# A change to a kernel

A Trainium2 kernel in raw Bass. Each change is traced through the code before it is run; then its result is given, and at the end why.

## The inputs

From the reference program:

~~~python
kernel_name = 'mk_macaron_d1_jaxref_r8_a5b7fc'
~~~

The reference program's inputs, by name, type and shape:

~~~text
L0_attn_x: float32 [1, 1024, 256]
L0_attn_Wq: float32 [256, 256]
L0_attn_Wk: float32 [256, 256]
L0_attn_Wv: float32 [256, 256]
L0_attn_Wo: float32 [256, 256]
L0_attn_norm_w: float32 [256]
L0_ffn_gate_w: float32 [16, 256]
L0_ffn_sgate_w: float32 [1, 256]
L0_ffn_w13: float32 [16, 352, 256]
L0_ffn_w2: float32 [16, 256, 176]
L0_ffn_shared_gate_up_w: float32 [1408, 256]
L0_ffn_shared_down_w: float32 [256, 704]
~~~

## The kernel

This version passes the check below. Parts that the changes do not touch are left out, as marked.

~~~python
import math
from contextlib import ExitStack
import numpy as np
import concourse.bass as bass
from concourse import mybir
F32 = mybir.dt.float32
F32R = mybir.dt.float32r
I32 = mybir.dt.int32
ALU = mybir.AluOpType
ACT = mybir.ActivationFunctionType
AX = mybir.AxisListType
P = 128
N = 1024
D = 256
KD = D // P
NT = N // P
HALF = 512
# ... lines 18 to 35 stand in the diff
NX, NY = 6, 4
ZR = 4
ZEROS = (NA - 1) * (NT + 1) + 1
# ... lines 39 to 48 stand in the diff
    a = a.unsqueeze(axis)
    shape = list(a.shape)
    shape[axis] = n
    return a.broadcast_to(shape)
def macaron(nc, x, w13, w2a, w2b, wsh1, wsh2, wgate, wkqv, woT, normw, consts, iconsts, out):
    ctx = ExitStack()
    def sb(name, shape, dt=F32):
        return ctx.enter_context(nc.sbuf_tensor(name, shape, dt))
    def sem(name):
        return ctx.enter_context(nc.semaphore(name))
    with ctx:
        ps = ctx.enter_context(nc.psum_tensor("ps", [P, 8, HALF], F32))
        slots_dram = nc.dram_tensor("slots", [SLOTS, ROW], F32, kind="Internal").ap()
        sums_dram = [[nc.dram_tensor(f"sums{f}_{a}", [N + P, D], F32, kind="Internal").ap() for a in range(NA)]
                     for f in range(2)]
        cst = sb("cst", [P, C_ALL])
        ics = sb("ics", [P, I_ALL], I32)
        X = sb("X", [P, NT, D])
        XR = sb("XR", [P, NT, ROW])
        XT = sb("XT", [P, KD, N])
        WH = sb("WH", [P, NE, KD, 2 * FE], F32R)
# ... lines 70 to 92 left out
        WS2 = sb("WS2", [P, NJ, D])
        WG = sb("WG", [P, KD, NC])
        WA = aside(KD, 3 * D)
        WO = aside(NH, D)
        nw = sb("nw", [P, NH])
# ... lines 98 to 103 stand in the diff
        st6 = sb("st6", [P, NT, 6])
        mv = sb("mv", [P, NT, 2])
        lnv = sb("lnv", [P, NT])
        rstd = sb("rstd", [P, NT])
        lg = sb("lg", [P, NT, NE])
        ex = sb("ex", [P, NT, NE])
        pr = sb("pr", [P, NT, NE])
        m8 = sb("m8", [P, NT, 8])
        t1 = sb("t1", [P, NT])
        t2 = sb("t2", [P, NT])
# ... lines 114 to 120 stand in the diff
        low = sb("low", [P, NE])
        high = sb("high", [P, NE])
        pos = sb("pos", [P, NT, TOPK], I32)
        cmp = sb("cmp", [P, TL, NE])
        v1 = sb("v1", [P, TL])
# ... lines 126 to 131 stand in the diff
                with nc.sbuf_tensor("ht", [P, 2, D], F32R) as ht_all:
                    with nc.sbuf_tensor("hl", [P, 2, D], F32R) as hl_all:
# ... lines 134 to 136 left out
        AR_HM = 4 * HALF + 2 * FE
        AR_YS = AR_HM + 2 * HM
        ar = sb("ar", [P, AR_YS + ZR * ROW])
        def area(at, n):
            return ar[:, at:at + n]
# ... lines 142 to 148 stand in the diff
        blank = area(AR_YS, ZR * ROW)
        back = aside(8 * (NA - 1), D)
        acb = [back[:, 4 * i:4 * i + 4, :].rearrange("p (a t) n -> p a t n", a=NA - 1) for i in range(NT // 2)]
        A = area(0, 2 * N).rearrange("p (h n) -> p h n", h=NH)
# ... lines 153 to 155 left out
        V = back[:, 0:NT, :]
# ... lines 157 to 160 left out
        U = [area(AR_YS + i * NH * P, NH * P).rearrange("p (h n) -> p h n", h=NH) for i in range(2)]
        ST = [aside(NH, P) for _ in range(3)]
        lf, ls, lm, G = (area(4 * HALF + i * NH * NT, NH * NT).rearrange("p (h t) -> p h t", h=NH) for i in range(4))
        SM = [aside(NH * P) for _ in range(3)]
        OT = [aside(NH, P) for _ in range(4)]
        Os = [cmp[:, p * 16:(p + 1) * 16, :].rearrange("p t e -> p (t e)").rearrange("p (h n) -> p h n", h=NH) for p in range(2)]
        rl = sb("rl", [P, NT])
        rr = sb("rr", [P, NT])
# ... lines 169 to 176 stand in the diff
        dump_no = ics[:, I_DUMP:I_DUMP + TL]
        s_x = [sem(f"s_x{q}") for q in range(4)]
        s_cst, s_ics, s_wg, s_ws, s_ws2, s_w2, s_wa, s_wo, s_fill, s_zero, s_zero2, s_init, s_out = (
            sem(n) for n in "s_cst s_ics s_wg s_ws s_ws2 s_w2 s_wa s_wo s_fill s_zero s_zero2 s_init s_out".split())
        s_we = [sem(f"s_we{q}") for q in range(NE // 4)]
        s_wh, s_wl, s_xl = (sem(n) for n in "s_wh s_wl s_xl".split())
# ... lines 183 to 190 stand in the diff
            sem(n) for n in "s_tx s_xtc s_l1 s_sil s_hma s_hm s_ht s_htc s_hl s_l2 s_y".split())
        s_sum = [sem(f"s_sum{a}") for a in range(NA)]
        s_acb = [sem(f"s_acb{i}") for i in range(NT // 2)]
        s_back, s_xa, s_xb, s_xu = sem("s_back"), sem("s_xa"), sem("s_xb"), sem("s_xu")
        a_kp, a_qp, a_sk, a_s2, a_sq, a_q, a_wo = (sem("a_" + n) for n in "kp qp sk s2 sq q wo".split())
        a_steps, a_L, a_K, a_A, a_e = (sem("a_" + n) for n in "steps L K A e".split())
# ... lines 197 to 202 left out
                eng.wait_ge(s, v)
        def half(h):
# ... lines 205 to 210 stand in the diff
            return (t % 2, 6 + t % 2, 3)[c]
        B_KT, B_SC, B_KV, B_Y = 4, 5, 6, 7
        def rates_to(c, t):
            return NT // 2 * c + (t // 2 + 1 if c < 2 else t + 1)
        def ups(f, u):
            return (NJ - 1) * (2 * f + u // NJ) + min(u % NJ + 1, NJ - 1)
# ... lines 217 to 222 left out
        def _(sp):
# ... lines 224 to 227 left out
            sp.dma_start(cst[:, :], consts).then_inc(s_cst, 16)
            sp.dma_start(WG[:, :, :], wgate).then_inc(s_wg, 16)
            load_x(2)
            load_x(3)
            sp.dma_start(ics[:, :], iconsts).then_inc(s_ics, 16)
# ... lines 233 to 242 stand in the diff
                sp.dma_start(WR[:, e:e + 4, :, :], w13[e:e + 4].rearrange("e k p n -> p e k n")).then_inc(s_we[e // 4], 16)
            sp.wait_ge(s_w2z, 2)
# ... lines 245 to 250 stand in the diff
                sp.dma_start(rows, spread(blank[:, 0:3 * D], 1, (NT + 1) // 3)).then_inc(s_zero, 16)
            def meanwhile(i):
                if i < ZEROS:
                    a, t = divmod(i + NT, NT + 1)
                    sp.dma_start(sums_dram[1][a][tok(t), :], zeros[:, 0:D]).then_inc(s_zero2, 16)
            for f in range(2):
                if f == 1:
                    sp.wait_ge(s_xu, NT)
# ... lines 259 to 273 stand in the diff
                    sp.wait_ge(s_sum[a], 16 * turns_of(a) * (f + 1))
                for q in range(NT // 2):
                    for a in range(LATE):
                        rows = sums_dram[f][a][0:N, :].rearrange("(p t) n -> p t n", p=P)[:, 2 * q:2 * q + 2, :]
                        sp.dma_start(acb[q][:, a, :, :], rows).then_inc(s_acb[q], 16)
# ... lines 279 to 290 left out
        def _(pe):
            def keep_warm(n, bank):
                for _ in range(n):
                    pe.matmul(ps[:, bank, :], warm[:, 0:P], warm[:, :], start=True, stop=True)
            def turned(c, t):
                pe.wait_ge(s_xn, NT * c + t + 1)
                wait(pe, s_xc, NT * c + t - (1 if c < 2 else 0))
                for k in range(KD):
                    mm = pe.transpose(ps[:, t_bank(c, t), k * P:(k + 1) * P], XR[:, t, k * P:(k + 1) * P], ident)
                mm.then_inc(s_tp, 1)
            def logits(f, t):
# ... lines 302 to 314 stand in the diff
                    pe.wait_ge(s_ws, 32)
                if u == 2:
                    pe.wait_ge(s_ws2, 32)
                wait(pe, s_uh, UNITS * f + u - 1)
                last = j == NJ - 1
                for k in range(KD):
                    mm = pe.matmul(ps[:, 4 + u % 2, :], WS1[:, k, 2 * j, :], XT[:, k, half(h)],
                                   start=k == 0, stop=k == KD - 1)
                mm.then_inc(s_ug, 1)
                if not last:
                    for k in range(KD):
                        mm = pe.matmul(ps[:, 6 + u % 2, :], WS1[:, k, 2 * j + 1, :], XT[:, k, half(h)],
                                       start=k == 0, stop=k == KD - 1)
                    mm.then_inc(s_uu, 1)
            def unit_out(f, u):
                h, j = u // NJ, u % NJ
# ... lines 331 to 340 stand in the diff
                    mm = pe.matmul(ps[:, 2 * h + i // 2, i % 2 * D:(i % 2 + 1) * D], Hs[u % 2][rows, tok(i)], WS2[rows, j, :],
                                   start=first and i % 2 == 0, stop=done, skip_group_check=True)
                mm.then_inc(s_u2, 1)
            def slot_turn(f, i):
                pe.wait_ge(s_xs[i % NX], 16 * (len(range(i % NX, TL, NX)) * f + i // NX + 1))
# ... lines 346 to 349 left out
                for k in range(KD):
                    mm = pe.transpose(ps[:, i % 2, k * P:(k + 1) * P], xs[i % NX][:, k * P:(k + 1) * P], ident)
                mm.then_inc(s_tx, 1)
            def slot_in(f, i, e):
                if i == 0:
# ... lines 355 to 361 stand in the diff
                for k in range(KD):
                    token = xt[i % 2][:, k * P:(k + 1) * P]
                    pe.matmul(to, token, WH[:, bass.ds(e, 1), k, :].rearrange("p a n -> p (a n)"), start=k == 0, stop=False)
                    pe.matmul(to, token, WL[:, bass.ds(e, 1), k, :].rearrange("p a n -> p (a n)"), start=False, stop=False)
                pe.wait_ge(s_xl, TL * f + i + 1)
                for k in range(KD):
                    mm = pe.matmul(to, xl[i % 2][:, k * P:(k + 1) * P], WH[:, bass.ds(e, 1), k, :].rearrange("p a n -> p (a n)"),
# ... lines 369 to 376 left out
            def slot_out(f, i, e):
# ... lines 378 to 395 left out
                pe.matmul(to, lo[:, P:2 * P], W2B[:, bass.ds(e, 1), :].rearrange("p a n -> p (a n)"), start=False, stop=True).then_inc(s_l2, 1)
            def expert(i):
                return nc.values_load(tab[0:1, i:i + 1], engines=[mybir.EngineType.PE], min_val=0, max_val=NE - 1,
                                      skip_runtime_bounds_check_because="a count of tiles, held at the last expert's number")
            def ffn(f):
# ... lines 401 to 419 stand in the diff
                e[0] = expert(0)
                slot_turn(f, 0)
                keep_warm(8, 6)
                for i in range(TL + 2):
                    if i < TL:
                        slot_in(f, i, e[i])
                    if i + 1 < TL:
                        e[i + 1] = expert(i + 1)
                        slot_turn(f, i + 1)
                    if 1 <= i <= TL:
# ... lines 430 to 437 stand in the diff
            def attention():
                def project(h, e, cols, bank, done):
                    for k in range(KD):
                        mm = pe.matmul(ps[:, bank + 2 * h + e, :], WA[:, k, cols + e * P:cols + (e + 1) * P], XT[:, k, half(h)],
# ... lines 442 to 504 left out
                def product(t):
# ... lines 506 to 512 left out
                    for k in range(NH):
# ... lines 514 to 519 stand in the diff
                        kv(i - 1)
# ... lines 521 to 530 left out
                    if 5 <= i < NT + 5:
                        turned(2, i - 5)
                    if i >= 6:
                        logits(1, i - 6)
                    if i >= NT + 1:
                        keep_warm(3, B_SC)
            pe.wait_ge(s_set, 1)
            keep_warm(6, 3)
            ffn(0)
            attention()
            ffn(1)
        @block.scalar
        def _(act):
            chain = [0]
            def rates(c, t, n):
                some = slice(t, t + n)
# ... lines 547 to 550 left out
            def copied(c, t):
                act.wait_ge(s_tp, NT * c + t + 1)
                src = ps[:, t_bank(c, t), 0:D].rearrange("p (k n) -> p k n", k=KD)
                act.activation(XT[:, :, tok(t)], src, ACT.Copy).then_inc(s_xc, 1)
            def norm(c):
                rates(c, 0, 2)
# ... lines 557 to 572 stand in the diff
                rows = slice(0, LAST if u % NJ == NJ - 1 else P)
                act.activation(Sg[u % 2][rows, :], ps[rows, 4 + u % 2, :], ACT.Silu).then_inc(s_usi, 1)
            def slots(f):
                def turned(i):
                    act.wait_ge(s_tx, TL * f + i + 1)
                    wait(act, s_l1, TL * f + i - 1)
                    act.activation(xt[i % 2], ps[:, i % 2, 0:D], ACT.Copy).then_inc(s_xtc, 1)
# ... lines 580 to 606 left out
            def part2(u):
                some = PARTED2.get(u, (0, 0))
                for e in range(*some):
                    if e == 0:
                        act.wait_ge(s_w2q, 32)
                    wait(act, s_w2d, e - 1)
# ... lines 613 to 619 stand in the diff
            def part(u):
                for e in range(*PARTED.get(u, (0, 0))):
                    if e % 4 == 0:
                        act.wait_ge(s_we[e // 4], 16)
                    act.activation(WH[:, e, :, :], WR[:, e, :, :], ACT.Copy).then_inc(s_wh, 1)
# ... lines 625 to 638 stand in the diff
                for h in range(2):
                    for e in range(NH):
                        act.wait_ge(a_kp, 2 * h + e + 1)
                        act.activation(A[:, e, half(h)], ps[:, 2 * h + e, :], ACT.Sigmoid).then_inc(a_sk, 1)
# ... lines 643 to 701 left out
                step(2)
# ... lines 703 to 708 stand in the diff
            act.preload_act_table_set("natural_log_exp_and_others")
            attention()
            ffn(1)
        @block.gpsimd
# ... lines 713 to 721 stand in the diff
                            in_=XR[:, t, :], in_offset=None).then_inc(s_disp, 16)
                    if f == 1 and t in (2, 5):
                        pool.wait_ge(s_disp, 16 * TOPK * (NT * f + t + 1))
            def gather_sums(f):
                pool.wait_ge((s_zero, s_zero2)[f], 16 * (NA, ZEROS)[f])
                pool.wait_ge(s_init, 16 * (f + 1))
                for i in range(TL):
                    a = TABLE[i]
                    pool.wait_ge(s_y, TL * f + i + 1)
                    wait(pool, s_sum[a], 16 * (turns_of(a) * f + turns_of(a, i)))
# ... lines 732 to 737 stand in the diff
                    pool.memset(SM[a][:, :], 0.0).then_inc(a_steps, 1)
# ... lines 739 to 776 left out
        def _(dve):
            chain = [0]
            def link(ins):
                chain[0] += 1
                ins.then_inc(s_chain, 1)
                dve.wait_ge(s_chain, chain[0])
            def experts(a):
                return spread(a, 2, NE)
            def stats(c, t):
# ... lines 786 to 793 left out
                link(dve.bn_stats(st6[:, t, :], X[:, t, :]))
                dve.bn_aggr(mv[:, t, :], st6[:, t, :]).then_inc(s_mv, 1)
            def scale(c, t):
# ... lines 797 to 811 stand in the diff
                    dve.wait_ge(s_uu, ups(f, u))
                wait(dve, s_u2, UNITS * f + u - 1)
                if u % NJ < NJ - 1:
                    ins = dve.tensor_tensor(Hs[u % 2], ps[:, 6 + u % 2, :], Sg[u % 2], ALU.mult)
                else:
                    ins = dve.tensor_tensor(Hs[u % 2][0:LAST, :], ps[LAST:P, 4 + u % 2, :], Sg[u % 2][0:LAST, :], ALU.mult)
                ins.then_inc(s_uh, 1)
            def part(f, u):
                for e in range(*PARTED.get(u, (0, 0))):
                    if f == 0:
                        dve.wait_ge(s_wh, e + 1)
                    elif e % 4 == 0:
                        dve.wait_ge(s_we[e // 4], 32)
                    dve.tensor_tensor(WL[:, e, :, :], WR[:, e, :, :], WH[:, e, :, :].bitcast(F32), ALU.subtract).then_inc(s_wl, 1)
            def part2(f, u):
                if f == 0:
                    for e in range(*PARTED2.get(u, (0, 0))):
# ... lines 829 to 835 stand in the diff
                        elif e == 0:
                            dve.wait_ge(s_w2, 32)
                        some = slice(e, e + W2_STEP)
                        dve.tensor_tensor(W2L[:, some, :], W2R[:, some, :], W2H[:, some, :].bitcast(F32), ALU.subtract).then_inc(s_w2l, 1)
            def shared_sum(t):
                dve.scalar_tensor_tensor(X[:, t, :], ps[:, t // 2, t % 2 * D:(t % 2 + 1) * D], gate[:, t:t + 1],
                                         X[:, t, :], ALU.mult, ALU.add).then_inc(s_xsh, 1)
            def shared_sums(f, h, units):
# ... lines 844 to 895 stand in the diff
                    link(dve.tensor_reduce(to, cmp[:, :, :], AX.X, ALU.add))
                if f > 0:
# ... lines 898 to 903 stand in the diff
                dve.tensor_tensor(valid[:, :], v1[:, :], v2[:, :], ALU.subtract).then_inc(s_tab, 1)
            def slots(f):
                def expert(i):
                    return nc.values_load(tab[0:1, i:i + 1], engines=[mybir.EngineType.DVE], min_val=0, max_val=NE - 1,
                                          skip_runtime_bounds_check_because="a count of tiles, held at the last expert's number")
                def hidden(i, e):
                    dve.wait_ge(s_xs[i % NX], 16 * (len(range(i % NX, TL, NX)) * f + i // NX + 1))
                    row = xs[i % NX]
# ... lines 912 to 919 left out
                def turned(i):
                    dve.wait_ge(s_htc, TL * f + i + 1)
                    wait(dve, s_l2, TL * f + i - 1)
                    dve.tensor_tensor(hl[i % 2], ps[:, 6 + i % 2, 0:2 * P], ht[i % 2].bitcast(F32), ALU.subtract).then_inc(s_hl, 1)
# ... lines 924 to 943 left out
            def combine(f, t):
                done = s_xa if f == 0 else s_xb
                if f == 1:
                    dve.wait_ge(s_back, 32)
                    dve.wait_ge(s_acb[t // 2], 32 * LATE)
                    for a in range(LATE):
                        wait(dve, s_xb, LATE * t + a if a > 0 else 0)
                        dve.tensor_tensor(X[:, t, :], X[:, t, :], acb[t // 2][:, a, t % 2, :], ALU.add).then_inc(s_xb, 1)
                if t >= NT // 2:
                    dve.wait_ge(s_u2, UNITS * (f + 1))
# ... lines 954 to 976 stand in the diff
                numbers()
                for h in range(2):
                    dve.wait_ge(a_s2, 2 * h + 2)
                    dve.tensor_scalar(K[:, :, half(h)], E1[:, :, half(h)], -1.0, 1.0, ALU.mult, ALU.add).then_inc(a_K, 1)
# ... lines 981 to 1028 left out
                for i in range(NT + 4):
# ... lines 1030 to 1037 left out
                        values(i + 2)
                    if 3 <= i < NT + 3:
# ... lines 1040 to 1045 stand in the diff
            dve.memset(ones[:, :], 1.0)
            dve.memset(eps_ln[:, :], LN_EPS)
# ... lines 1048 to 1062 stand in the diff
    def tiles(w):
        return np.ascontiguousarray(w.reshape(-1, P, w.shape[1]).transpose(1, 0, 2))
# ... lines 1065 to 1069 left out
    s, t = np.arange(P)[:, None], np.arange(P)[None, :]
    tri = (s <= t).astype(np.float32)
    c = np.zeros((P, C_ALL), np.float32)
    c[:, C_ID:C_ID + P] = np.eye(P)
# ... lines 1074 to 1081 stand in the diff
    ic[:, I_TOK:I_TOK + NT] = s * NT + np.arange(NT)
    ic[:, I_DUMP:I_DUMP + TL] = N + s
    return {
        "x": tiles(a["L0_attn_x"][0]),
# ... lines 1086 to 1107 left out
~~~

## The check

Each version is built for the chip and then run in the instruction-level simulator with its race detector on. The run must end, and the outputs must be finite and agree with the reference within bounds. A version can fail by a data race, a semaphore race, a deadlock, NaN or inf, wrong values, a read of memory that it has not written, or a refusal by the build. The simulator fills memory that was never written with NaN and refuses most reads of bytes that still belong to an earlier tile.

## Change 1, to the kernel above

~~~diff
--- before.py
+++ after.py
@@ -18,18 +18,19 @@
 NE, TOPK = 16, 4
 FE, FS = 176, 704
 KE = FE // 2
-PARTED = {3: (0, 3), 4: (3, 6), 5: (6, 9), 6: (9, 13), 7: (13, NE)}
+PARTED = {2: (0, 4), 3: (4, 8), 4: (8, 12), 5: (12, NE)}
 FA, RB = P, P // 2
 FB = FE - FA
 W2_STEP = 4
-PARTED2 = {8: (0, 8), 9: (8, NE)}
+PARTED2 = {6: (0, 8), 7: (8, NE)}
 HM = FA + 2 * RB
 NC = NE + 1
 CH = 64
 NH = 2
 LN_EPS, RMS_EPS = 1e-5, 1e-6
 TL = (TOPK * N + NE * (P - 1)) // P
-SLOTS = TL * P
+CAP = N + P
+SLOTS = NE * CAP + P
 R_CF, R_ID, ROW = D, D + NE, D + NE + 4
 NA = 3
 TABLE = [i % NA for i in range(TL)]
@@ -39,10 +40,14 @@
 NJ = 6
 LAST = FS - (NJ - 1) * P
 UNITS = 2 * NJ
-FRONT = UNITS - 1
+FRONT = (9, 8)
+HT = NT // 2
 SHARED = NT + NT // 2
-C_ID, C_TRI, C_LE, C_SE, C_ST, C_SLOT, C_TILE = 0, 128, 384, 512, 640, 768, 768 + TL
-C_ALL = C_TILE + TL
+C_ID, C_TRI, C_LE, C_SE, C_ST, C_SLOT = 0, 128, 384, 512, 512 + HT * NE, 512 + 2 * HT * NE
+C_TILE = C_SLOT + TL
+C_BASE = C_TILE + TL
+C_ALL = C_BASE + NE
+RK = 256
 I_TOK, I_DUMP = 0, NT
 I_ALL = NT + TL
 def spread(a, axis, n):
@@ -98,6 +103,7 @@
         eps_ln = sb("eps_ln", [P, 1])
         eps_rms = sb("eps_rms", [P, 1])
         one = sb("one", [P, 1])
+        mark = sb("mark", [P, 1])
         ones = sb("ones", [P, P])
         zeros = sb("zeros", [P, ROW])
         warm = sb("warm", [P, HALF], mybir.dt.bfloat16)
@@ -114,7 +120,7 @@
         sgt = sb("sgt", [P, NT])
         gate = sb("gate", [P, NT])
         gt = sb("gt", [P, NT, NE])
-        upto = sb("upto", [P, NE, NT])
+        upto = [sb(f"upto{h}", [P, NE, HT]) for h in range(2)]
         ti = sb("ti", [P, NE], I32)
         tf = sb("tf", [P, NE])
         cum = sb("cum", [P, NE])
@@ -126,6 +132,8 @@
         v2 = sb("v2", [P, TL])
         valid = sb("valid", [P, TL], I32)
         tab = sb("tab", [P, TL], I32)
+        first_row = sb("first_row", [P, TL], I32)
+        last_row = sb("last_row", [P, NE], I32)
         idx = sb("idx", [P, TL], I32)
         with nc.sbuf_tensor("xt", [P, 2, D], F32R) as xt_all:
             with nc.sbuf_tensor("xl", [P, 2, D], F32R) as xl_all:
@@ -142,7 +150,7 @@
         Sg = [area(h * HALF, HALF) for h in range(2)]
         Hs = [area((2 + h) * HALF, HALF) for h in range(2)]
         sg = [area(4 * HALF + h * FE, FE) for h in range(2)]
-        eq, ce = (area(4 * HALF + 2 * FE - (2 - i) * NT * NE, NT * NE).rearrange("p (t e) -> p t e", e=NE) for i in range(2))
+        eq, ce, by_e = (area(4 * HALF + 2 * FE - (3 - i) * HT * NE, HT * NE).rearrange("p (t e) -> p t e", e=NE) for i in range(3))
         hm = [area(AR_HM + h * HM, HM) for h in range(2)]
         xs = [XR[:, i, :] for i in range(NX)]
         ys = [area(AR_YS + i * D, D) for i in range(NY)]
@@ -169,8 +177,9 @@
         ident = cst[:, C_ID:C_ID + P]
         tri2 = cst[:, C_TRI:C_TRI + NH * P].bitcast(I32)
         minus_later = cst[:, C_LE:C_LE + P]
-        scan_e = cst[:, C_SE:C_SE + P]
-        scan_t = cst[:, C_ST:C_ST + P]
+        scan_e = cst[:, C_SE:C_SE + HT * NE]
+        scan_t = cst[:, C_ST:C_ST + HT * NE]
+        base1 = cst[:, C_BASE:C_BASE + NE]
         slot_no = cst[:, C_SLOT:C_SLOT + TL]
         tile_no = cst[:, C_TILE:C_TILE + TL]
         token_no = ics[:, I_TOK:I_TOK + NT]
@@ -183,8 +192,9 @@
         s_w2z, s_w2q, s_w2h, s_w2l, s_w2b, s_w2t, s_w2d = (sem(n) for n in "s_w2z s_w2q s_w2h s_w2l s_w2b s_w2t s_w2d".split())
         s_set, s_ids = sem("s_set"), sem("s_ids")
         s_mv, s_ln, s_rs, s_xn, s_tp, s_xc = (sem(n) for n in "s_mv s_ln s_rs s_xn s_tp s_xc".split())
-        s_lg, s_lgc, s_ex, s_sgx, s_sel, s_rank, s_pos, s_disp, s_tab, s_chain = (
-            sem(n) for n in "s_lg s_lgc s_ex s_sgx s_sel s_rank s_pos s_disp s_tab s_chain".split())
+        s_lg, s_lgc, s_ex, s_sgx, s_sel, s_rank, s_cnt, s_pos, s_disp, s_last, s_tab, s_chain = (
+            sem(n) for n in "s_lg s_lgc s_ex s_sgx s_sel s_rank s_cnt s_pos s_disp s_last s_tab s_chain".split())
+        s_added = sem("s_added")
         s_ug, s_uu, s_usi, s_uh, s_u2, s_xsh = (sem(n) for n in "s_ug s_uu s_usi s_uh s_u2 s_xsh".split())
         s_xs = [sem(f"s_xs{i}") for i in range(NX)]
         s_tx, s_xtc, s_l1, s_sil, s_hma, s_hm, s_ht, s_htc, s_hl, s_l2, s_y = (
@@ -205,6 +215,8 @@
             return slice(h * HALF, (h + 1) * HALF)
         def tok(t):
             return slice(t * P, (t + 1) * P)
+        def tiles_of(h):
+            return slice(HT * h, HT * (h + 1))
         def quarter(q):
             return slice(q * D, (q + 1) * D)
         def t_bank(c, t):
@@ -233,10 +245,7 @@
             sp.dma_start(WS1[:, :, 0:4, :], wsh1[:, :, 0:4, :]).then_inc(s_ws, 16)
             sp.dma_start(WS2[:, 0:2, :], wsh2[:, 0:2, :]).then_inc(s_ws, 16)
             sp.wait_ge(s_set, 1)
-            fill = slots_dram.rearrange("(p t) n -> p (t n)", p=P)
-            most = TL // ZR * ZR * ROW
-            sp.dma_start(fill[:, 0:most].rearrange("p (t n) -> p t n", n=ZR * ROW), spread(blank, 1, TL // ZR)).then_inc(s_fill, 16)
-            sp.dma_start(fill[:, most:], blank[:, 0:TL % ZR * ROW]).then_inc(s_fill, 16)
+            sp.dma_start(slots_dram[NE * CAP:, :], zeros[:, :]).then_inc(s_fill, 16)
             sp.dma_start(WS1[:, :, 4:, :], wsh1[:, :, 4:, :]).then_inc(s_ws2, 16)
             sp.dma_start(WS2[:, 2:, :], wsh2[:, 2:, :]).then_inc(s_ws2, 16)
             for e in range(0, NE, 4):
@@ -245,6 +254,14 @@
             for at in (0, RB):
                 sp.dma_start(W2Q[at:at + FB, :, :], w2b).then_inc(s_w2q, 16)
             sp.dma_start(W2R[:, :, :], w2a).then_inc(s_w2, 16)
+            def row(of, i):
+                return nc.values_load(of[0:1, i:i + 1], engines=[mybir.EngineType.SP], min_val=0, max_val=NE * CAP,
+                                      skip_runtime_bounds_check_because="a row of an expert's, held at the last ones")
+            def tails(f):
+                sp.wait_ge(s_last, f + 1)
+                for e in range(NE):
+                    sp.dma_start(slots_dram[bass.ds(row(last_row, e), P), :], zeros[:, :]).then_inc(s_fill, 16)
+            tails(0)
             sp.dma_start(sums_dram[0][0][N:N + P, :], zeros[:, 0:D]).then_inc(s_zero, 16)
             for a in range(1, NA):
                 rows = sums_dram[0][a][:, :].rearrange("(p t) n -> p (t n)", p=P).rearrange("p (t n) -> p t n", n=3 * D)
@@ -259,15 +276,19 @@
                     for e in range(0, NE, 4):
                         sp.dma_start(WR[:, e:e + 4, :, :], w13[e:e + 4].rearrange("e k p n -> p e k n")).then_inc(s_we[e // 4], 16)
                     sp.dma_start(W2R[:, :, :], w2a).then_inc(s_w2, 16)
+                    tails(1)
+                sp.wait_ge(s_tab, f + 1)
+                sp.wait_ge(s_fill, 16 * (1 + NE * (f + 1)))
                 sp.wait_ge(s_disp, 16 * NT * TOPK * (f + 1))
                 for i in range(TL):
                     wait(sp, s_hm, TL * f + i - NX + 1)
-                    sp.dma_start(xs[i % NX], slots_dram[tok(i), :]).then_inc(s_xs[i % NX], 16)
+                    sp.dma_start(xs[i % NX], slots_dram[bass.ds(row(first_row, i), P), :]).then_inc(s_xs[i % NX], 16)
                     if i == NX - 1:
                         sp.wait_ge(s_xsh, SHARED * f + NT)
                         sp.dma_start(sums_dram[f][0][0:N, :].rearrange("(p t) n -> p t n", p=P), X[:, :, :]).then_inc(s_init, 16)
                     if f == 0 and i >= NX:
                         meanwhile(i - NX)
+                sp.wait_ge(s_added, f + 1)
                 sp.wait_ge(s_sum[LATE], 16 * turns_of(LATE) * (f + 1))
                 sp.dma_start(X[:, :, :], sums_dram[f][LATE][0:N, :].rearrange("(p t) n -> p t n", p=P)).then_inc(s_back, 16)
                 for a in range(LATE):
@@ -302,13 +323,19 @@
                 pe.wait_ge(s_xc, NT * 2 * f + t + 1)
                 for k in range(KD):
                     mm = pe.matmul(ps[:, 2, t * NC:(t + 1) * NC], XT[:, k, tok(t)], WG[:, k, :], start=k == 0, stop=k == KD - 1)
-                if t == NT - 1:
+                if t % HT == HT - 1:
                     mm.then_inc(s_lg, 1)
-            def ranks(f):
-                pe.wait_ge(s_sel, f + 1)
-                pe.matmul(ps[:, 3, 0:NT * NE], ones[:, :], upto[:, :, :].rearrange("p e t -> p t e"), start=True, stop=False)
-                pe.matmul(ps[:, 3, 0:NT * NE], minus_later, gt[:, :, :].rearrange("p t e -> p (t e)"), start=False, stop=True)
-                pe.matmul(ps[:, 3, NT * NE:NT * NE + NE], ones[:, :], upto[:, :, NT - 1], start=True, stop=True).then_inc(s_rank, 1)
+            def ranks(f, h):
+                pe.wait_ge(s_sel, 2 * f + h + 1)
+                to = ps[:, 3, RK + h * HT * NE:RK + (h + 1) * HT * NE]
+                pe.matmul(to, ones[:, :], upto[h][:, :, :].rearrange("p e t -> p t e"), start=True, stop=False)
+                if h == 1:
+                    pe.matmul(to, ones[:, :], spread(upto[0][:, :, HT - 1], 1, HT), start=False, stop=False)
+                pe.matmul(to, minus_later, gt[:, tiles_of(h), :].rearrange("p t e -> p (t e)"), start=False, stop=True).then_inc(s_rank, 1)
+                if h == 1:
+                    count = ps[:, 3, RK + NT * NE:RK + NT * NE + NE]
+                    pe.matmul(count, ones[:, :], upto[0][:, :, HT - 1], start=True, stop=False)
+                    pe.matmul(count, ones[:, :], upto[1][:, :, HT - 1], start=False, stop=True).then_inc(s_cnt, 1)
             def unit_in(f, u):
                 h, j = u // NJ, u % NJ
                 if u == 0:
@@ -331,10 +358,10 @@
                 if u == 0:
                     pe.wait_ge(s_xc, NT * (2 * f + 1))
                 if u == NJ:
-                    pe.wait_ge(s_pos, f + 1)
-                if u == FRONT:
+                    pe.wait_ge(s_tab, f + 1)
+                if u == FRONT[f]:
                     pe.wait_ge(s_y, TL * (f + 1))
-                first, done = j == 0 or u == FRONT, j == NJ - 1 or u == FRONT - 1
+                first, done = j == 0 or u == FRONT[f], j == NJ - 1 or u == FRONT[f] - 1
                 pe.wait_ge(s_uh, UNITS * f + u + 1)
                 rows = slice(0, LAST if j == NJ - 1 else P)
                 for i in range(4):
@@ -355,7 +382,7 @@
                     pe.wait_ge(s_wl, NE * (f + 1))
                 pe.wait_ge(s_xtc, TL * f + i + 1)
                 if i < 2:
-                    pe.wait_ge(s_uh, UNITS * f + FRONT)
+                    pe.wait_ge(s_uh, UNITS * f + FRONT[f])
                 else:
                     pe.wait_ge(s_hm, TL * f + i - 1)
                 to = ps[:, 4 + i % 2, 0:2 * FE]
@@ -401,19 +428,33 @@
                 if f == 0:
                     pe.wait_ge(s_cst, 16)
                     pe.wait_ge(s_wg, 16)
-                    for t in range(NT + 1):
-                        if t < NT:
+                    for t in range(HT + 1):
+                        if t < HT:
                             turned(0, t)
                         if t > 0:
                             logits(0, t - 1)
-                unit_in(f, 0)
-                ranks(f)
-                unit_in(f, 1)
-                unit_out(f, 0)
-                for u in range(2, FRONT):
+                    unit_in(0, 0)
+                    ranks(0, 0)
+                    unit_in(0, 1)
+                    for t in range(HT, NT + 1):
+                        if t < NT:
+                            turned(0, t)
+                        if t > HT:
+                            logits(0, t - 1)
+                    unit_out(0, 0)
+                    unit_in(0, 2)
+                    ranks(0, 1)
+                else:
+                    unit_in(1, 0)
+                    ranks(1, 1)
+                    unit_in(1, 1)
+                    unit_out(1, 0)
+                    unit_in(1, 2)
+                unit_out(f, 1)
+                for u in range(3, FRONT[f]):
                     unit_in(f, u)
                     unit_out(f, u - 1)
-                unit_out(f, FRONT - 1)
+                unit_out(f, FRONT[f] - 1)
                 keep_warm((6, 18)[f], 6)
                 pe.wait_ge(s_tab, f + 1)
                 e = [None] * TL
@@ -430,8 +471,8 @@
                         slot_hidden(f, i - 1)
                     if i >= 2:
                         slot_out(f, i - 2, e[i - 2])
-                unit_in(f, FRONT)
-                for u in range(FRONT + 1, UNITS):
+                unit_in(f, FRONT[f])
+                for u in range(FRONT[f] + 1, UNITS):
                     unit_in(f, u)
                     unit_out(f, u - 1)
                 unit_out(f, UNITS - 1)
@@ -514,6 +555,8 @@
                         mm = pe.matmul(ps[:, B_Y, D:D + 1], Os[t % 2][:, k, :], ones[:, 0:1], start=k == 0, stop=k == NH - 1)
                     mm.then_inc(f_y, 1)
                 for i in range(NT + 6):
+                    if i == NT + 3:
+                        ranks(1, 0)
                     if i < NT:
                         turn_k(i)
                     if 1 <= i < NT:
@@ -557,16 +600,18 @@
                 for q in range(1, 4):
                     copied(c, 2 * q - 2)
                     copied(c, 2 * q - 1)
+                    if c == 0 and 2 * q == HT:
+                        router(0, 0)
                     rates(c, 2 * q, 2)
                 if c > 0:
                     act.preload_act_table(ACT.Sigmoid)
                 for t in range(NT - 2, NT):
                     copied(c, t)
-            def router(f):
-                act.wait_ge(s_lgc, f + 1)
-                act.activation(ex[:, :, :], lg[:, :, :], ACT.Exp).then_inc(s_ex, 1)
-                sgate = ps[:, 2, 0:NT * NC].rearrange("p (t c) -> p t c", c=NC)[:, :, NE]
-                act.activation(sgt[:, :], sgate, ACT.Exp, scale=-1.0).then_inc(s_sgx, 1)
+            def router(f, h):
+                act.wait_ge(s_lgc, 2 * f + h + 1)
+                act.activation(ex[:, tiles_of(h), :], lg[:, tiles_of(h), :], ACT.Exp).then_inc(s_ex, 1)
+                sgate = ps[:, 2, 0:NT * NC].rearrange("p (t c) -> p t c", c=NC)[:, tiles_of(h), NE]
+                act.activation(sgt[:, tiles_of(h)], sgate, ACT.Exp, scale=-1.0).then_inc(s_sgx, 1)
             def unit(f, u):
                 act.wait_ge(s_ug, UNITS * f + u + 1)
                 wait(act, s_uh, UNITS * f + u - 1)
@@ -613,7 +658,7 @@
                     act.activation(w2t[e % 2][RB:P, :], W2Q[RB:P, e, :], ACT.Copy).then_inc(s_w2t, 1)
                 for e in range(*some, W2_STEP):
                     act.activation(W2B[0:RB, e:e + W2_STEP, :], W2Q[0:RB, e:e + W2_STEP, :], ACT.Copy).then_inc(s_w2b, 1)
-                if u == FRONT - 1:
+                if u == FRONT[0] - 1:
                     act.wait_ge(s_w2, 16)
                     for e in range(0, NE, W2_STEP):
                         act.activation(W2H[:, e:e + W2_STEP, :], W2R[:, e:e + W2_STEP, :], ACT.Copy).then_inc(s_w2h, 1)
@@ -625,14 +670,15 @@
             def ffn(f):
                 if f == 0:
                     norm(0)
-                router(f)
-                for u in range(FRONT):
+                    unit(0, 0)
+                router(f, 1)
+                for u in range(1 - f, FRONT[f]):
                     unit(f, u)
                     if f == 0:
                         part(u)
                         part2(u)
                 slots(f)
-                for u in range(FRONT, UNITS):
+                for u in range(FRONT[f], UNITS):
                     unit(f, u)
             def attention():
                 norm(1)
@@ -703,6 +749,8 @@
                 decays(3)
                 for i in range(3, NT + 5):
                     step(i)
+                    if i == NT + 1:
+                        router(1, 0)
             act.preload_act_table_set("natural_log_exp_and_others")
             act.wait_ge(s_set, 1)
             ffn(0)
@@ -713,9 +761,8 @@
         def _(pool):
             def dispatch(f):
                 pool.wait_ge(s_ids, f + 1)
-                pool.wait_ge(s_fill, 32)
-                pool.wait_ge(s_pos, f + 1)
                 for t in range(NT):
+                    pool.wait_ge(s_pos, 2 * f + t // HT + 1)
                     for r in range(TOPK):
                         pool.indirect_dma_start(
                             out=slots_dram[:, :], out_offset=bass.IndirectOffsetOnAxis(ap=pos[:, t, r:r + 1], axis=0),
@@ -732,6 +779,7 @@
                     pool.indirect_dma_start(
                         out=sums_dram[f][a][:, :], out_offset=bass.IndirectOffsetOnAxis(ap=idx[:, i:i + 1], axis=0),
                         in_=ys[i % NY], in_offset=None, compute_op=ALU.add).then_inc(s_sum[a], 16)
+                pool.memset(mark[:, :], 0.0).then_inc(s_added, 1)
             def attention():
                 pool.wait_ge(s_l1, TL)
                 for a in range(3):
@@ -797,15 +845,15 @@
                 dve.wait_ge(s_rs, rates_to(c, t))
                 dve.wait_ge(s_mv, NT * c + t + 1)
                 dve.tensor_scalar(XR[:, t, 0:D], X[:, t, :], mv[:, t, 0:1], rstd[:, t:t + 1], ALU.subtract, ALU.mult).then_inc(s_xn, 1)
-            def norm(c, added):
-                for t in range(NT):
+            def norm(c, tiles, added):
+                for t in tiles:
                     added(t)
                     stats(c, t)
-                    if t >= 2 and t % 2 == 0:
+                    if t > tiles[0] and t % 2 == 0:
                         scale(c, t - 2)
                         scale(c, t - 1)
-                scale(c, NT - 2)
-                scale(c, NT - 1)
+                scale(c, tiles[-1] - 1)
+                scale(c, tiles[-1])
             def unit(f, u):
                 dve.wait_ge(s_usi, UNITS * f + u + 1)
                 if u % NJ < NJ - 1:
@@ -829,7 +877,7 @@
                         dve.wait_ge(s_w2t, e + 1)
                         dve.tensor_tensor(W2B[RB:P, e, :], W2Q[RB:P, e, :], w2t[e % 2][RB:P, :].bitcast(F32),
                                           ALU.subtract).then_inc(s_w2d, 1)
-                if u == FRONT - 1:
+                if u == FRONT[f] - 1:
                     for e in range(0, NE, W2_STEP):
                         if f == 0:
                             dve.wait_ge(s_w2h, e // W2_STEP + 1)
@@ -844,52 +892,58 @@
                 dve.wait_ge(s_u2, UNITS * f + units)
                 for i in range(4):
                     shared_sum(4 * h + i)
-            def choose(f):
-                dve.wait_ge(s_lg, f + 1)
-                logit = ps[:, 2, 0:NT * NC].rearrange("p (t c) -> p t c", c=NC)[:, :, 0:NE]
-                link(dve.tensor_reduce(t1[:, :], logit, AX.X, ALU.max))
-                dve.tensor_tensor(lg[:, :, :], logit, experts(t1[:, :]), ALU.subtract).then_inc(s_lgc, 1)
-                dve.wait_ge(s_ex, f + 1)
-                link(dve.tensor_reduce(t1[:, :], ex[:, :, :], AX.X, ALU.add))
-                link(dve.reciprocal(t2[:, :], t1[:, :]))
-                link(dve.tensor_tensor(pr[:, :, :], ex[:, :, :], experts(t2[:, :]), ALU.mult))
-                for t in range(NT - 1):
-                    dve.max(m8[:, t, :], pr[:, t, :])
-                link(dve.max(m8[:, NT - 1, :], pr[:, NT - 1, :]))
-                kth = experts(m8[:, :, TOPK - 1])
-                dve.tensor_tensor(gt[:, :, :], pr[:, :, :], kth, ALU.is_gt)
-                link(dve.tensor_tensor(eq[:, :, :], pr[:, :, :], kth, ALU.is_equal))
-                dve.tensor_reduce(t1[:, :], gt[:, :, :], AX.X, ALU.add)
-                link(dve.tensor_tensor_scan(ce[:, :, :].rearrange("p t e -> p (t e)"), scan_e,
-                                            eq[:, :, :].rearrange("p t e -> p (t e)"), 0.0, ALU.mult, ALU.add))
-                link(dve.tensor_tensor(lg[:, :, :], ce[:, :, :], experts(t1[:, :]), ALU.add))
-                link(dve.scalar_tensor_tensor(ex[:, :, :], lg[:, :, :], float(TOPK), eq[:, :, :], ALU.is_le, ALU.mult))
-                link(dve.tensor_tensor(gt[:, :, :], gt[:, :, :], ex[:, :, :], ALU.add))
-                link(dve.tensor_copy(ce[:, :, :].rearrange("p t e -> p (t e)").rearrange("p (e t) -> p e t", t=NT),
-                                     gt[:, :, :].rearrange("p t e -> p e t")))
-                dve.tensor_tensor_scan(upto[:, :, :].rearrange("p e t -> p (e t)"), scan_t,
-                                       ce[:, :, :].rearrange("p t e -> p (t e)"), 0.0, ALU.mult, ALU.add).then_inc(s_sel, 1)
-                dve.scalar_tensor_tensor(XR[:, :, R_CF:R_CF + NE], pr[:, :, :], 0.5, gt[:, :, :], ALU.mult, ALU.mult)
-                dve.wait_ge(s_sgx, f + 1)
-                link(dve.tensor_scalar(t2[:, :], sgt[:, :], 1.0, 2.0, ALU.add, ALU.mult))
-                link(dve.reciprocal(gate[:, :], t2[:, :]))
-            def places(f):
-                dve.wait_ge(s_rank, f + 1)
-                count = ps[:, 3, NT * NE:NT * NE + NE]
+            def choose(f, h):
+                some = tiles_of(h)
+                dve.wait_ge(s_lg, 2 * f + h + 1)
+                logit = ps[:, 2, 0:NT * NC].rearrange("p (t c) -> p t c", c=NC)[:, some, 0:NE]
+                link(dve.tensor_reduce(t1[:, some], logit, AX.X, ALU.max))
+                dve.tensor_tensor(lg[:, some, :], logit, experts(t1[:, some]), ALU.subtract).then_inc(s_lgc, 1)
+                dve.wait_ge(s_ex, 2 * f + h + 1)
+                link(dve.tensor_reduce(t1[:, some], ex[:, some, :], AX.X, ALU.add))
+                link(dve.reciprocal(t2[:, some], t1[:, some]))
+                link(dve.tensor_tensor(pr[:, some, :], ex[:, some, :], experts(t2[:, some]), ALU.mult))
+                for t in range(HT * h, HT * (h + 1)):
+                    ins = dve.max(m8[:, t, :], pr[:, t, :])
+                link(ins)
+                kth = experts(m8[:, some, TOPK - 1])
+                dve.tensor_tensor(gt[:, some, :], pr[:, some, :], kth, ALU.is_gt)
+                link(dve.tensor_tensor(eq, pr[:, some, :], kth, ALU.is_equal))
+                dve.tensor_reduce(t1[:, some], gt[:, some, :], AX.X, ALU.add)
+                link(dve.tensor_tensor_scan(ce.rearrange("p t e -> p (t e)"), scan_e,
+                                            eq.rearrange("p t e -> p (t e)"), 0.0, ALU.mult, ALU.add))
+                link(dve.tensor_tensor(lg[:, some, :], ce, experts(t1[:, some]), ALU.add))
+                link(dve.scalar_tensor_tensor(ex[:, some, :], lg[:, some, :], float(TOPK), eq, ALU.is_le, ALU.mult))
+                link(dve.tensor_tensor(gt[:, some, :], gt[:, some, :], ex[:, some, :], ALU.add))
+                link(dve.tensor_copy(by_e.rearrange("p t e -> p (t e)").rearrange("p (e t) -> p e t", t=HT),
+                                     gt[:, some, :].rearrange("p t e -> p e t")))
+                dve.tensor_tensor_scan(upto[h][:, :, :].rearrange("p e t -> p (e t)"), scan_t,
+                                       by_e.rearrange("p t e -> p (t e)"), 0.0, ALU.mult, ALU.add).then_inc(s_sel, 1)
+                dve.scalar_tensor_tensor(XR[:, some, R_CF:R_CF + NE], pr[:, some, :], 0.5, gt[:, some, :], ALU.mult, ALU.mult)
+                dve.wait_ge(s_sgx, 2 * f + h + 1)
+                link(dve.tensor_scalar(t2[:, some], sgt[:, some], 1.0, 2.0, ALU.add, ALU.mult))
+                link(dve.reciprocal(gate[:, some], t2[:, some]))
+            def places(f, h):
+                some = tiles_of(h)
+                dve.wait_ge(s_rank, 2 * f + h + 1)
+                rank = ps[:, 3, RK + h * HT * NE:RK + (h + 1) * HT * NE].rearrange("p (t e) -> p t e", e=NE)
+                link(dve.tensor_tensor(lg[:, some, :], rank, spread(base1, 1, HT), ALU.add))
+                link(dve.tensor_tensor(ex[:, some, :], lg[:, some, :], gt[:, some, :], ALU.mult))
+                for t in range(HT * h, HT * (h + 1)):
+                    ins = dve.max(m8[:, t, :], ex[:, t, :])
+                link(ins)
+                dve.tensor_scalar(pos[:, some, :], m8[:, some, 0:TOPK], -1.0, None, ALU.add).then_inc(s_pos, 1)
+            def counts(f):
+                dve.wait_ge(s_cnt, f + 1)
+                count = ps[:, 3, RK + NT * NE:RK + NT * NE + NE]
+                dve.scalar_tensor_tensor(last_row[:, :], count, -1.0, base1, ALU.add, ALU.add).then_inc(s_last, 1)
                 link(dve.tensor_scalar(ti[:, :], count, float(P - 1), None, ALU.add))
                 link(dve.tensor_scalar(ti[:, :], ti[:, :], 7, None, ALU.logical_shift_right))
                 link(dve.tensor_copy(tf[:, :], ti[:, :]))
                 link(dve.tensor_tensor_scan(cum[:, :], ones[:, 0:NE], tf[:, :], 0.0, ALU.mult, ALU.add))
                 link(dve.tensor_tensor(low[:, :], cum[:, :], tf[:, :], ALU.subtract))
                 link(dve.tensor_scalar(low[:, :], low[:, :], float(P), None, ALU.mult))
-                rank = ps[:, 3, 0:NT * NE].rearrange("p (t e) -> p t e", e=NE)
-                link(dve.tensor_tensor(lg[:, :, :], rank, spread(low[:, :], 1, NT), ALU.add))
-                link(dve.scalar_tensor_tensor(ex[:, :, :], lg[:, :, :], 1.0, gt[:, :, :], ALU.add, ALU.mult))
-                for t in range(NT - 1):
-                    dve.max(m8[:, t, :], ex[:, t, :])
-                link(dve.max(m8[:, NT - 1, :], ex[:, NT - 1, :]))
                 dve.tensor_tensor(high[:, :], low[:, :], count, ALU.add)
-                dve.tensor_scalar(pos[:, :, :], m8[:, :, 0:TOPK], -1.0, None, ALU.add).then_inc(s_pos, 1)
+                link(dve.tensor_scalar(tf[:, :], tf[:, :], float(-P), float(CAP), ALU.mult, ALU.add))
             def tables(f):
                 def ge(to, number, limit):
                     link(dve.tensor_tensor(cmp[:, :, :], spread(number, 2, NE), spread(limit, 1, TL), ALU.is_ge))
@@ -898,6 +952,10 @@
                     dve.wait_ge(s_sum[TABLE[TL - 1]], 16 * turns_of(TABLE[TL - 1]) * f)
                 dve.tensor_copy(idx[:, :], dump_no)
                 ge(v1[:, :], tile_no, cum[:, :])
+                link(dve.tensor_tensor(cmp[:, :, :], cmp[:, :, :], spread(tf[:, :], 1, TL), ALU.mult))
+                link(dve.tensor_reduce(v2[:, :], cmp[:, :, :], AX.X, ALU.add))
+                link(dve.scalar_tensor_tensor(v2[:, :], tile_no, float(P), v2[:, :], ALU.mult, ALU.add))
+                dve.tensor_scalar(first_row[:, :], v2[:, :], float(NE * CAP), None, ALU.min)
                 link(dve.tensor_scalar(tab[:, :], v1[:, :], float(NE - 1), None, ALU.min))
                 ge(v1[:, :], slot_no, low[:, :])
                 ge(v2[:, :], slot_no, high[:, :])
@@ -954,23 +1012,29 @@
                     dve.wait_ge(done, LATE * (t + 1))
                     shared_sum(t)
             def ffn(f):
-                choose(f)
-                places(f)
-                unit(f, 0)
-                unit(f, 1)
+                if f == 0:
+                    unit(0, 0)
+                    choose(0, 1)
+                    unit(0, 1)
+                    places(0, 1)
+                else:
+                    choose(1, 1)
+                    places(1, 1)
+                    unit(1, 0)
+                    unit(1, 1)
+                counts(f)
                 tables(f)
-                for u in range(2, NJ + 1):
-                    unit(f, u)
-                    part(f, u)
-                shared_sums(f, 0, NJ)
-                for u in range(NJ + 1, FRONT):
+                for u in range(2, FRONT[f]):
                     unit(f, u)
                     part(f, u)
                     part2(f, u)
-                shared_sums(f, 1, FRONT)
+                    if u == NJ:
+                        shared_sums(f, 0, NJ)
+                shared_sums(f, 1, FRONT[f])
                 slots(f)
-                for u in range(FRONT, UNITS):
-                    unit(f, u)
+                if f == 0:
+                    for u in range(FRONT[f], UNITS):
+                        unit(f, u)
             def numbers():
                 dve.tensor_copy(XR[:, :, R_ID:R_ID + 1].bitcast(I32), token_no.unsqueeze(2)).then_inc(s_ids, 1)
             def attention():
@@ -1040,6 +1104,10 @@
                         stats(2, i - 3)
                     if i >= 4:
                         scale(2, i - 4)
+                    if i == NT + 1:
+                        choose(1, 0)
+                    if i == NT + 2:
+                        places(1, 0)
             dve.memset(blank, 0.0)
             dve.memset(zeros[:, :], 0.0)
             dve.memset(warm[:, :], 0.0)
@@ -1048,15 +1116,21 @@
             dve.memset(eps_rms[:, :], RMS_EPS)
             dve.memset(one[:, :], 1.0).then_inc(s_set, 1)
             dve.memset(XR[:, :, R_ID:ROW], 0.0)
-            norm(0, lambda t: None)
+            norm(0, range(HT), lambda t: None)
             dve.wait_ge(s_ics, 16)
             numbers()
             dve.wait_ge(s_cst, 16)
+            choose(0, 0)
+            places(0, 0)
+            norm(0, range(HT, NT), lambda t: None)
             ffn(0)
-            norm(1, lambda t: combine(0, t))
+            norm(1, range(NT), lambda t: combine(0, t))
             attention()
             ffn(1)
             for t in range(NT):
+                if t < 2:
+                    unit(1, FRONT[1] + 2 * t)
+                    unit(1, FRONT[1] + 2 * t + 1)
                 combine(1, t)
 def layout(inputs):
     a = {k: np.asarray(v) for k, v in inputs.items()}
@@ -1074,8 +1148,10 @@
     c[:, C_TRI:C_TRI + P] = tri
     c[:, C_TRI + P:C_TRI + 2 * P] = tri
     c[:, C_LE:C_LE + P] = -(s >= t).astype(np.float32)
-    c[:, C_SE:C_SE + P] = t % NE != 0
-    c[:, C_ST:C_ST + P] = t % NT != 0
+    half = np.arange(HT * NE)
+    c[:, C_SE:C_SE + HT * NE] = half % NE != 0
+    c[:, C_ST:C_ST + HT * NE] = half % HT != 0
+    c[:, C_BASE:C_BASE + NE] = np.arange(NE) * CAP + 1
     c[:, C_SLOT:C_SLOT + TL] = np.arange(TL) * P + s
     c[:, C_TILE:C_TILE + TL] = np.arange(TL)
     ic = np.zeros((P, I_ALL), np.int32)
~~~

### Trace

**Step 1. Hunks in order.**
- Constants: `PARTED`, `PARTED2`, `CAP = 1152`, `SLOTS = 16*1152+128 = 18560`, `FRONT = (9, 8)`, `HT = 4`, `RK = 256`, `C_BASE`.
- New SBUF: `mark`, `upto` in two halves, `first_row`, `last_row`, `by_e`; `eq` and `ce` are halved.
- New semaphores: `s_cnt`, `s_last`, `s_added`.
- SP: the whole fill becomes one 128-row zero block plus `tails(f)`; slot loads start at `row(first_row, i)`.
- PE: `s_lg` fires per half; `ranks(f, h)` writes bank 3 from column 256; the `ffn` order changes; `ranks(1, 0)` enters attention at `i == NT + 3`.
- ACT: `router(f, h)` per half, one call inside `norm(0)` and one after `step(9)`.
- Pool: the fill wait is dropped, `s_pos` is awaited per half, and a `mark` memset ends the gather.
- - DVE: `choose` and `places` are split per half, `counts` is taken out of `places`, and `tables` also computes `first_row`; f=1's late units move into the last loop.
- Layout: half-length scan masks and `base1`.

**Step 2. Do slot rows collide or stay unwritten?** `base1` is e*1152+1 and `pos` subtracts 1, so expert e owns rows from e*1152. `last_row` is count-1+base1 = e*1152+count. A tail zeroes 128 rows; with count at most 1024 it ends at (e+1)*1152 or earlier. The last possible end is 18432 = `NE * CAP`, where the permanent zero block begins. Within one pass tails and dispatched rows are disjoint, so there the removed `pool.wait_ge(s_fill, 32)` protects no shared row.

**Step 3. Does `first_row` name the right tile?** `tf` becomes 1152 - 128*tiles. For tile i of expert e the masked sum plus 128*i is e*1152 + 128*(i - tiles before). Past the last tile the sum is at least 18432 and `ALU.min` holds it there. A partial tile reads at most 127 rows past count, which the tail covers. SP waits on `s_tab`, on `s_fill` at 16*(1+16(f+1)) = 272 then 528, and on `s_disp`. The increments are 1 + 16 per f, so the counts agree.

**Step 4. Can f=0 lock up?** DVE norms tiles 0..3 (scales 0,1 at t=2, then 2,3), then runs `choose(0,0)`, awaiting `s_lg` 1. PE gives that after `logits(0,3)`. ACT reaches `router(0,0)` at q=2, after copying tiles 2 and 3. PE then runs `unit_in(0,0)`, whose weights SP issued earlier, and `ranks(0,0)`. DVE continues with tiles 4..7, and ACT's `rates(0,4,2)` follows the router. `tails(0)` awaits `s_last`, whose producers need only loads issued earlier on SP. No cycle appears.

**Step 5. Bank 2 in f=0.** `logits(0,4)` writes bank 2 after tile 4's copy (`s_xc` 5). ACT makes that copy after `router(0,0)` has read `sgate`; DVE's logit reads precede `s_lgc`, which that router awaited. Both readers are ordered. `unit_out(0,0)` reuses banks 0 and 1 after `s_xc` 8, and banks 2 and 3 wait for `s_tab`.

**Step 6. Bank 3 in `ranks(f, 1)`.** The rank matmul ends with `.then_inc(s_rank, 1)`. Two more matmuls then write `count`, columns 384..399 of the same bank, and only they increment `s_cnt`. DVE's `places(f, 1)` waits on `s_rank` at 2f+2 and at once reads `ps[:, 3, 320:384]`. Does anything hold the count matmuls until that read ends? Between the two increments PE has no wait. The old code put the one increment on the last of its three matmuls, so its reader started after all of them. Columns are disjoint, but the Trainium skill's PSUM page says a TensorE write and a VectorE read in one bank and quadrant collide even at disjoint columns, and nothing arbitrates. All 128 partitions are used by both. This pair is unordered, first met at f=0.

**Step 7. Bank 3 in attention.** `t_bank(2, t)` is 3, with transposes in columns 0..255; `RK = 256` separates the bytes only. At PE i=11 `ranks(1,0)` increments `s_rank` to 3, then `turned(2, 6)` runs. It waits for `s_xn` 23 and `s_xc` 22. DVE gave the former by `scale(2,6)` at its i=10, before `places(1,0)`; the latter concerns tile 5's copy. Neither wait depends on `places(1,0)` reading ranks. The transposes can therefore write bank 3 during DVE's read.

**Step 8. Bank 2 in attention.** `logits(1,3)` raises `s_lg` to 3 at PE i=9; `choose(1,0)` then reads bank 2. `logits(1,4)` at i=10 writes the same bank after `s_xc` 21. Its tile 4 was scaled at DVE i=8, ahead of `choose(1,0)`. DVE's read is not among its waits. The exact copy inside ACT's `step` is in omitted lines, so whether ACT's `sgate` read is ordered stays open; the conflict in step 6 does not rest on it.

**Step 9. Remaining places.**
- Rank arithmetic: h=1 adds `upto[0][:, :, HT - 1]`, and the count sums both halves; correct.
- `by_e` starts at 2048+352-64 and `eq` at 2208, above attention's printed `G` end at 2112.
- f=1's units 8..11 are issued at t=0 and 1, before `combine` awaits `s_u2` 24 at t=4, so that wait can be met.
- `part2` keys 6 and 7 lie before both fronts, and the last-unit branches use 8 and 7.
- `s_added` is incremented by a Pool memset while `s_sum` still guards the data.
- `first_row` is not linked, but `s_tab` comes from later instructions on DVE's in-order queue, after further links.
- Reuse of `first_row` and `last_row` at f=1 follows the f=0 slot loads, which DVE awaited through `s_xs`.

**Step 10. Weighing.** Values, rows and waits hold together on paper. The weak point is PSUM: the split routing has PE write banks 3 and 2 while DVE reads them, with bytes disjoint and banks shared. The earliest is the count matmuls against `places(0,1)`; the closest in time in attention is `turned(2,6)` against `places(1,0)`. The forecast is a PSUM bank conflict reported as a data race. The residual doubt is whether the detector judges by bank or by byte; by byte the version would likely pass.

Verdict before the run: it fails with a data race (chance of passing: 40 in 100).

### Result

The version failed with a data race.

~~~text
PsumBankConflict: PSUM bank conflict (core 0): DVE READ(ps) and the earlier PE WRITE(ps) both use PSUM bank 3, partitions 0-31, and nothing orders them: the earlier instruction is PE instruction #61 and engine DVE is only synchronized with PE instructions through #59.
Prior Instruction I-1349 :  PE Matmult out=[dt.float32@ps_set+1920:[[4096, 128], [1, 16]]] in=[dt.float32@upto1_set+3:[[64, 128], [4, 16]], dt.float32@ones_set:[[128, 128], [1, 128]]] start_tensor_calc=False stop_tensor_calc=True tile_size=(128, 128) tile_position=(0, 0)  update:S[s_cnt]++1
Current Instruction I-9701 : DVE TensorTensor wait:S[s_rank]>=2 out=[dt.float32@lg_set+64:[[128, 128], [1, 64]]] in=[dt.float32@ps_set+1856:[[4096, 128], [1, 64]], dt.float32@cst_set+734:[[750, 128], [0, 4], [1, 16]]] op=AluOpType.add  update:S[s_chain]++1
~~~

## Trying a fix

Step 6 found this: the message's PE Matmult at ps+1920 (bank 3, column 384) is the second count matmul with `s_cnt`, while the DVE add at ps+1856 (column 320) waits only for `s_rank` 2. `places(f, 1)` must wait for `s_cnt`. Steps 7 and 8 name the like slips; `ranks(1, 0)` also lacks a wait for tile 5's copy.

~~~diff
--- before.py
+++ after.py
@@ -322,4 +322,6 @@
             def logits(f, t):
                 pe.wait_ge(s_xc, NT * 2 * f + t + 1)
+                if t == HT:
+                    pe.wait_ge(s_sgx, 2 * f + 1)
                 for k in range(KD):
                     mm = pe.matmul(ps[:, 2, t * NC:(t + 1) * NC], XT[:, k, tok(t)], WG[:, k, :], start=k == 0, stop=k == KD - 1)
@@ -556,6 +558,4 @@
                     mm.then_inc(f_y, 1)
                 for i in range(NT + 6):
-                    if i == NT + 3:
-                        ranks(1, 0)
                     if i < NT:
                         turn_k(i)
@@ -572,4 +572,8 @@
                     if i == 5:
                         pe.wait_ge(a_v, NT // 2)
+                    if i == NT + 3:
+                        pe.wait_ge(s_xc, NT * 2 + i - 5)
+                        ranks(1, 0)
+                        pe.wait_ge(s_pos, 3)
                     if 5 <= i < NT + 5:
                         turned(2, i - 5)
@@ -926,4 +930,6 @@
                 some = tiles_of(h)
                 dve.wait_ge(s_rank, 2 * f + h + 1)
+                if h == 1:
+                    dve.wait_ge(s_cnt, f + 1)
                 rank = ps[:, 3, RK + h * HT * NE:RK + (h + 1) * HT * NE].rearrange("p (t e) -> p t e", e=NE)
                 link(dve.tensor_tensor(lg[:, some, :], rank, spread(base1, 1, HT), ALU.add))
~~~

`s_cnt` orders both count matmuls before the read. In attention `s_xc` 22, `s_pos` 3 and `s_sgx` 3 order the neighbouring reads of banks 3 and 2. DVE reaches `places(1, 0)` right after the scale that `turned(2, 6)` already needs, so a lock-up is unlikely, though parts of the loops are left out. A hidden fault may remain, above all the `tails` writes beside the indirect dispatch into `slots_dram`, or a semaphore race. Passing is somewhat likelier than not. Chance of passing: 62 in 100.

The patched version passed the check.

The run confirms that the patched version passes the check; it was not run on a chip. The `s_cnt` wait cures the reported conflict and gives up only the overlap of the count matmuls with the read in `places(f, 1)`. The attention waits for `s_pos` 3 and `s_sgx` 3 rest on steps 7 and 8, and no run tested them alone; their placement leans on left-out loop lines. So does the remark that `ranks(1, 0)` lacks a wait for tile 5's copy: it waits for `s_sel` 3, which follows `router(1, 0)` on ACT, and the lines that place that copy before or after the router are left out. The added wait for `s_xc` 22 orders the copy in either case. In `logits`, the `s_sgx` wait for f=0 adds order that step 5 already found.

## Why change 1 failed

The deciding rule is the one step 6 takes from the Trainium skill's PSUM page: a TensorE write and a VectorE access in one bank and quadrant that nothing orders can collide even at disjoint columns.

A chip can be harmed: the page gives `PSUM_COLLISION`, mostly with wrong data read, when the accesses overlap. This kernel on a chip: not run.

The trace in hindsight. The forecast was right, and step 6 decided it. Its numbers hold.

The result settles step 10's doubt: for accesses of two engines to PSUM that nothing orders, this check judges by bank and quadrant, not by byte. The remark that by byte the version "would likely pass" is not run.

Steps 7 and 8 named further conflicts that the message does not reach. Their numbers stand on a recount. The patched version orders both: PE waits for `s_pos` 3 between `ranks(1, 0)` and `turned(2, 6)`, and for `s_sgx` 3 before `logits(1, 4)`. Step 8 rested partly on left-out ACT lines and said so. Step 7 did not look at ACT's copy of tile 5 against the writes of `ranks(1, 0)`, which are also in bank 3.

To carry over. When a group of matmuls into one PSUM bank gets an earlier semaphore increment so that a reader can start sooner, check every matmul after that increment that writes the same bank and quadrant, even at other columns: either the read waits for that matmul, or that matmul waits until the read has completed.
